# A change to a kernel

A Trainium2 kernel in raw Bass. Each change is traced through the code before it is run; then its result is given, and at the end why.

## The inputs

The reference program's inputs, by name, type and shape:

~~~text
x: float32 [3125, 64]
src: int32 [103125]
dst: int32 [103125]
edge_attr_32: float32 [103125, 32]
edge_attr_64: float32 [103125, 64]
edge_type_200: int32 [103125]
edge_weight: float32 [103125]
node_vec: float32 [3125]
L0_gnn_rel_emb: float32 [2, 200, 64]
L0_gnn_w_loop: float32 [2, 64, 64]
L0_gnn_w_fwd: float32 [2, 64, 64]
L0_gnn_w_bwd: float32 [2, 64, 64]
L1_gnn_msg_w1: float32 [2, 96, 64]
L1_gnn_msg_b1: float32 [2, 64]
L1_gnn_msg_w2: float32 [2, 64, 64]
L1_gnn_msg_b2: float32 [2, 64]
L1_gnn_upd_w1: float32 [128, 64]
L1_gnn_upd_b1: float32 [64]
L1_gnn_upd_w2: float32 [64, 64]
L1_gnn_upd_b2: float32 [64]
L2_gnn_init_w: float32 [64, 128]
L2_gnn_init_b: float32 [128]
L2_gnn_te_w1: float32 [128, 128]
L2_gnn_te_b1: float32 [128]
L2_gnn_te_w2: float32 [128, 128]
L2_gnn_te_b2: float32 [128]
L2_gnn_gat_w0: float32 [128, 256]
L2_gnn_att_src0: float32 [8, 32]
L2_gnn_att_dst0: float32 [8, 32]
L2_gnn_gat_b0: float32 [256]
L2_gnn_adj_w0: float32 [128, 256]
L2_gnn_adj_b0: float32 [256]
L2_gnn_bn_g0: float32 [256]
L2_gnn_bn_b0: float32 [256]
L2_gnn_gat_w1: float32 [256, 256]
L2_gnn_att_src1: float32 [8, 32]
L2_gnn_att_dst1: float32 [8, 32]
L2_gnn_gat_b1: float32 [256]
L2_gnn_adj_w1: float32 [256, 256]
L2_gnn_adj_b1: float32 [256]
L2_gnn_bn_g1: float32 [256]
L2_gnn_bn_b1: float32 [256]
L2_gnn_gat_w2: float32 [256, 128]
L2_gnn_att_src2: float32 [8, 16]
L2_gnn_att_dst2: float32 [8, 16]
L2_gnn_gat_b2: float32 [128]
L2_gnn_adj_w2: float32 [256, 128]
L2_gnn_adj_b2: float32 [128]
L2_gnn_bn_g2: float32 [128]
L2_gnn_bn_b2: float32 [128]
L2_gnn_out_w: float32 [128, 64]
L2_gnn_out_b: float32 [64]
L3_gnn_WQ: float32 [64, 64]
L3_gnn_bQ: float32 [64]
L3_gnn_WK: float32 [64, 64]
L3_gnn_bK: float32 [64]
L3_gnn_WE: float32 [64, 64]
L3_gnn_bE: float32 [64]
L3_gnn_WV: float32 [64, 64]
L3_gnn_bV: float32 [64]
~~~

## The kernel

This version passes the check below. Parts that the changes do not touch are left out, as marked.

~~~python
from contextlib import ExitStack
import numpy as np
import concourse.bass as bass
from concourse import mybir
F32 = mybir.dt.float32
I32 = mybir.dt.int32
BF16 = mybir.dt.bfloat16
ALU = mybir.AluOpType
ACT = mybir.ActivationFunctionType
AX = mybir.AxisListType
P = 128
N, E, DIM = 3125, 103125, 64
NB = -(-N // P)
NP = NB * P
GROUP = 4
GE = GROUP * P
PAIR = 2
BATCH = PAIR * GROUP
TURN_STEPS = 8
TURNS = -(-((E + NB * (P - 1)) // P) // (TURN_STEPS * BATCH))
STEPS = TURNS * TURN_STEPS
TILES = STEPS * BATCH
KT = -(-TILES // P)
# ... lines 24 to 27 left out
LEVELS = [(size, TURNS * sum(sizes.count(size) for sizes in SIZES)) for size in (8, 4, 2, 1)]
# ... lines 29 to 38 left out
HALF_REL = 100
HEADS = 8
PARTS = 3
RING, TWO = 4, 2
FAR = -1.0e30
CHUNK = 512
SPAN = 4
SPANS = [(b, min(SPAN, NB - b)) for b in range(0, NB, SPAN)]
ds = bass.ds
class Mem:
    pass
def build(nc, a, out):
    m = Mem()
    m.norms = 0
    with ExitStack() as ctx:
        def sb(name, shape, dt=F32):
            return ctx.enter_context(nc.sbuf_tensor(name, shape, dt))
        def dram(name, shape, dt=F32):
            return nc.dram_tensor(name, shape, dt, kind="Internal").ap()
        m.dst_rows = dram("dst_rows", [NTP, P])
        m.rel_rows = dram("rel_rows", [NTP, P])
# ... lines 60 to 65 stand in the diff
        m.node_count = dram("node_count", [NP, 1])
        m.node_start = dram("node_start", [NP, 1])
        m.x_table = dram("x_table", [NP, DIM])
        m.pre_table = dram("pre_table", [NP, 2 * DIM])
        m.xw_table = dram("xw_table", [NP, 272])
        m.xw_table2 = dram("xw_table2", [NP, 144])
        m.ident = sb("ident", [P, P])
        m.iota_row = sb("iota_row", [P, P])
        m.iota_col = sb("iota_col", [P, 1])
        m.ones = sb("ones", [P, P])
        m.src_i = sb("src_i", [P, NTP], I32)
        m.dst_l = sb("dst_l", [P, NTP])
        m.w_fwd = sb("w_fwd", [P, NTP])
        m.w_bwd = sb("w_bwd", [P, NTP])
        m.run_end = sb("run_end", [P, NTP])
        m.unsorted = sb("unsorted", [1, 1], I32)
        m.late = sb("late", [P, KT])
        m.blk_col = sb("blk_col", [P, KT])
        m.first_col = sb("first_col", [P, KT], I32)
        m.first_tab = sb("first_tab", [1, TURNS * TURN_BLOCKS], I32)
# ... lines 86 to 88 left out
        m.ps = [ctx.enter_context(nc.psum_tensor(f"bank{i}", [P, 512], F32)) for i in range(8)]
# ... lines 90 to 105 left out
        with ExitStack() as c:
            def cb(name, shape, dt=F32):
                return c.enter_context(nc.sbuf_tensor(name, shape, dt))
# ... lines 109 to 114 left out
            for layer in range(3):
                gat_tables(nc, m, a, layer, cur)
                gat_pass(nc, m, layer)
                gat_nodes(nc, m, a, layer, cur, nxt)
# ... lines 119 to 131 left out
class Stage:
    def __init__(self, nc, name):
        self.nc, self.name, self.stack, self.sems = nc, name, ExitStack(), []
    def sem(self, name):
        s = self.nc.alloc_semaphore(f"{self.name}_{name}")
        self.sems.append(s)
        return s
    def pair(self, name):
        return [self.sem(f"{name}_{q}") for q in range(2)]
    def sb(self, name, shape, dt=F32):
        return self.stack.enter_context(self.nc.sbuf_tensor(f"{self.name}_{name}", shape, dt))
    def pair_sb(self, name, shape, dt=F32):
        return [self.sb(f"{name}_{q}", shape, dt) for q in range(2)]
# ... lines 145 to 151 left out
def spread(ap, count):
    return ap.unsqueeze(2).to_broadcast([ap.shape[0], ap.shape[1], count])
def repeat(ap, count):
    return ap.unsqueeze(1).to_broadcast([ap.shape[0], count, ap.shape[1]])
def constants(nc, m):
    with Stage(nc, "const") as st:
        made = st.sem("const_made")
        zeroed = st.sem("ident_zeroed")
        with nc.Block() as block:
            @block.gpsimd
            def _(pool):
                pool.iota(m.iota_row[:, :], [[1, P]], base=0, channel_multiplier=0,
                          allow_small_or_imprecise_dtypes=True).then_inc(made, 1)
                pool.iota(m.iota_col[:, :], [[1, 1]], base=0, channel_multiplier=1,
# ... lines 166 to 173 left out
def group_tables(nc, m, a):
    with Stage(nc, "groups") as st:
        loaded, cast, counted, totals = st.sem("dst_loaded"), st.sem("dst_cast"), st.sem("counted"), st.sem("totals")
        step, idx_made, placed, turned = st.sem("step"), st.sem("ids_made"), st.sem("groups_placed"), st.sem("blocks_turned")
# ... lines 178 to 180 left out
        first = st.sb("first_edge", [P, NB + 1])
# ... lines 182 to 185 left out
        SEG = len(LEVELS) * NB
        count, begin = st.sb("count", [P, SEG]), st.sb("begin", [P, SEG])
# ... lines 188 to 193 left out
        ids, limit, offset = (slots[:, i, :] for i in range(3))
# ... lines 195 to 197 left out
        def tables():
            for tab, rows in ((m.block_tab, blk_ps), (m.first_tab, first_ps)):
                groups = tab[0:1, :].rearrange("o (t s) -> o t s", s=HALF_BLOCKS)
                for i, t in enumerate(range(0, 2 * TURNS, CUT)):
                    size = min(CUT, 2 * TURNS - t)
                    tiles = rows[i][0:1, 0:size * HALF].rearrange("o (t c) -> o t c", t=size)
                    at = 0
                    for r in range(HALF_TURN):
                        tile = r * BATCH
                        for z in SIZES[r]:
                            yield groups[:, t:t + size, at:at + 1], tiles[:, :, tile:tile + 1]
                            at, tile = at + 1, tile + z
        with nc.Block() as block:
# ... lines 211 to 215 left out
            def _(dve):
                n = [0]
                def then(ins):
                    n[0] += 1
                    ins.then_inc(step, 1)
                    dve.wait_ge(step, n[0])
# ... lines 222 to 282 left out
            def _(pe):
# ... lines 284 to 286 left out
                for t, rows in ((m.blk_col, blk_ps), (clip, first_ps)):
                    for k in range(KT):
                        at = k % GROUP * P
                        ins = pe.transpose(rows[k // GROUP][0:1, at:at + P], t[:, k:k + 1], m.ident[:, :])
                ins.then_inc(turned, 1)
def edge_columns(nc, m, a):
    with Stage(nc, "cols") as st:
        gathered = st.sem("edges_gathered")
        ready, turned, kept, wrote = st.sem("rows_ready"), st.sem("turned"), st.sem("kept"), st.sem("rows_written")
        step = st.sem("step")
# ... lines 297 to 299 left out
        src, dst, rel = (st.sb(n, [P, KT, P]) for n in ("src", "dst", "rel"))
        wf, wb, end, run = (st.sb(n, [P, KT, P]) for n in ("wf", "wb", "end", "run"))
        tmp = st.sb("tmp", [P, KT, P])
        count, counted = st.sb("count", [P, P]), st.sem("counted")
        COLUMNS = [(k, min(SPAN, KT - k)) for k in range(0, KT, SPAN)]
        with nc.Block() as block:
            @block.sync
            def _(sp):
                sp.wait_ge(ready, 1)
                for rows, tile in ((m.dst_rows, dst), (m.rel_rows, rel), (m.run_rows, run)):
                    sp.dma_start(rows.rearrange("(k p) e -> p k e", p=P), tile[:, :, :]).then_inc(wrote, 16)
# ... lines 311 to 325 left out
            def _(dve):
                n = [0]
                def then(ins):
                    n[0] += 1
                    ins.then_inc(step, 1)
                    dve.wait_ge(step, n[0])
# ... lines 332 to 394 left out
def sort_edges(nc, m, a):
    with Stage(nc, "sort") as st:
        loaded, cast, zeroed, cleared = st.sem("loaded"), st.sem("cast"), st.sem("zeroed"), st.sem("cleared")
        picked, spread_out, row_made, matched, earlier = (st.sem(s) for s in ("picked", "diagonal", "row", "matched", "earlier"))
# ... lines 399 to 409 left out
        diag, same, before = st.sb("diag", [ER, ER]), st.sb("same", [ER, ER]), st.sb("before", [ER, ER])
        base, total, within, new = (st.sb(s, [ER, 1]) for s in ("base", "total", "within", "new"))
# ... lines 412 to 417 left out
        with nc.Block() as block:
            @block.sync
            def _(sp):
                with sp.If(is_unsorted(sp, m) > 0):
# ... lines 422 to 428 left out
                    with sp.Fori(0, EC) as c:
                        sp.wait_ge(delivered, c + 1)
                        sp.dma_start(at32[:, :].unsqueeze(1), attr32[:, ds(c, 1), :]).then_inc(attr_in, 16)
                        sp.dma_start(at64[:, :].unsqueeze(1), attr64[:, ds(c, 1), :]).then_inc(attr_in, 16)
            @block.gpsimd
            def _(pool):
                def at(index):
                    return bass.IndirectOffsetOnAxis(ap=index, axis=0)
                with pool.If(is_unsorted(pool, m) > 0):
# ... lines 438 to 443 left out
                    with pool.Fori(0, EC) as c:
                        pool.wait_ge(picked, c * 2 + 2)
                        pool.sem_inc(passed, 1)
                        pool.indirect_dma_start(base[:, :], None, m.node_count, at(index[:, :])).then_inc(got, 16)
                        pool.wait_ge(renewed, c + 1)
                        pool.sem_inc(passed, 1)
                        pool.indirect_dma_start(m.node_count, at(index[:, :]), new[:, :], None).then_inc(counted, 16)
# ... lines 451 to 454 left out
                    with pool.Fori(0, EC) as c:
                        pool.wait_ge(chosen, c * 2 + 2)
                        pool.sem_inc(passed, 1)
                        pool.indirect_dma_start(base[:, :], None, m.node_start, at(index[:, :])).then_inc(found, 16)
# ... lines 459 to 461 left out
                        pool.indirect_dma_start(m.sorted_edges, at(pos_i[:, 0:1]), value[:, :], None).then_inc(rows_sent, 16)
                        pool.indirect_dma_start(m.sorted_attr_32, at(pos_i[:, 0:1]), at32[:, :], None).then_inc(attr_sent, 16)
                        pool.indirect_dma_start(m.sorted_attr_64, at(pos_i[:, 0:1]), at64[:, :], None).then_inc(attr_sent, 16)
# ... lines 465 to 468 left out
            def _(dve):
                with dve.If(is_unsorted(dve, m) > 0):
# ... lines 471 to 500 left out
                    with dve.Fori(0, EC) as c:
                        dve.wait_ge(delivered, c + 1)
                        dve.tensor_copy(index[:, :], edges[:, ds(c, 1), 1]).then_inc(chosen, 1)
                        dve.tensor_copy(value[:, :].unsqueeze(1), edges[:, ds(c, 1), :]).then_inc(chosen, 1)
# ... lines 505 to 518 left out
class Step:
# ... lines 520 to 525 left out
    def at(self, per, plus):
# ... lines 527 to 531 left out
    def of(self, ring):
        return self.r % ring
    def total(self, per, plus):
        return self.at(per * TURN_STEPS, per * self.r + plus)
    def count(self, per, plus):
        return self.at(per * (TURN_STEPS // RING), per * (self.r // RING) + plus)
    def before(self, weights, plus=0, lag=0):
        ahead, r = divmod(self.r - lag, TURN_STEPS)
        return self.at(sum(weights), sum(weights) * ahead + sum(weights[:r]) + plus)
    def loaded(self, weights):
        return self.at(sum(weights[self.q::RING]), sum(weights[self.q:self.r + 1:RING]))
# ... lines 543 to 546 left out
    def step(self):
        return ds(self.total(1, 0), 1)
def pipeline(eng, *parts):
    last = max(part[0] for part in parts)
    early = max([part[0] + part[2] for part in parts if len(part) > 2], default=0)
    head = -(-max(last, early) // TURN_STEPS) * TURN_STEPS
    def at(times):
        for t in times:
            for lag, part, *count in parts:
                if 0 <= t - lag < (count[0] if count else STEPS):
                    part(Step(None, t - lag))
    at(range(head))
    with eng.Fori(head // TURN_STEPS, TURNS) as turn:
        for r in range(TURN_STEPS):
            for lag, part, *count in parts:
                if not count:
                    part(Step(turn, r - lag))
    at(range(STEPS, STEPS + last))
def in_turn(first, second):
    for i in range(len(SPANS) + 1):
        if i < len(SPANS):
            first(i, *SPANS[i])
        if i:
            second(i - 1, *SPANS[i - 1])
def blocks_by_two(eng, part):
    with eng.Fori(0, NB // 2) as t:
        for q in range(2):
            part(t * 2 + q if q else t * 2, q)
    if NB % 2:
        part(NB - 1, 0)
def ring_sb(st, name, size, shape, dt=F32):
    return [st.sb(f"{name}_{q}", shape, dt) for q in range(size)]
def ring_sem(st, name, size):
    return [st.sem(f"{name}_{q}") for q in range(size)]
def wait_past(eng, sem, value):
    if not isinstance(value, int) or value > 0:
        eng.wait_ge(sem, value)
def blocks_of(nc, eng, m, n, with_last=False):
    more = BLOCKS_OF[n.r - 1] if with_last else 0
    groups = ds(n.before(BLOCKS_OF, -more), more + n.blocks)
    _, ids = nc.values_load_multi_w_load_instructions(m.block_tab[0:1, groups], engines=[eng.engine], min_val=0, max_val=NB - 1,
                                                        skip_runtime_bounds_check_because="group_tables makes them in range")
    return ids
class Gather:
    def __init__(self, nc, m, st, table, width):
        self.m, self.table = m, table
        self.rows = ring_sb(st, "rows", RING, [P, BATCH, width])
        self.index = ring_sb(st, "index", RING, [P, BATCH], I32)
        self.index_made = st.sem("index_made")
        self.gathered = ring_sem(st, "gathered", RING)
        self.passed = st.sem("passed")
    def bring_index(self, act):
        def part(n):
            wait_past(act, self.gathered[n.q], n.count(16 * BATCH, 0))
            act.activation(self.index[n.q][:, :], self.m.src_i[:, n.items()], ACT.Copy).then_inc(self.index_made, 1)
        return part
    def program(self, pool, used):
        def gather(n):
# ... lines 605 to 607 left out
            for j in range(BATCH):
                pool.indirect_dma_start(self.rows[n.q][:, j, :], None, self.table,
                                        bass.IndirectOffsetOnAxis(ap=self.index[n.q][:, j:j + 1], axis=0))\
                    .then_inc(self.gathered[n.q], 16)
        pipeline(pool, (0, gather))
    def wait(self, eng, n):
        eng.wait_ge(self.gathered[n.q], n.count(16 * BATCH, 16 * BATCH))
class Hot:
    def __init__(self, m, st, ring):
        self.m, self.ring = m, ring
        self.half = ring_sb(st, "hot_half", RING, [P, BATCH, P], BF16)
        self.full = ring_sb(st, "hot", ring, [P, BATCH, P])
        self.hot_in = ring_sem(st, "hot_in", RING)
# ... lines 621 to 623 left out
    def load(self, sp):
        def part(n):
            q = n.q
            sp.wait_ge(self.widened, n.total(1, 1))
            sp.dma_start(self.half[q][:, :, :].rearrange("p b e -> p (b e)").unsqueeze(1), self.m.edge_hots[:, n.step(), :])\
              .then_inc(self.hot_in[q], 16)
        return part
    def widen(self, act, summed, sums):
        def part(n):
            q = n.q
            act.wait_ge(self.hot_in[q], n.count(16, 16))
            wait_past(act, summed, n.before(sums, 0, self.ring - 1))
            act.activation(self.full[n.of(self.ring)][:, :, :], self.half[q][:, :, :], ACT.Copy).then_inc(self.widened, 1)
        return part
    def wait(self, eng, n):
        eng.wait_ge(self.widened, n.total(1, RING + 1))
def sum_groups(pe, n, hot, msg, banks, width, summed):
    for g, tiles in enumerate(n.groups):
        for j in tiles:
            ins = pe.matmul(place(banks, g, width), hot[:, j, :], msg[:, j, 0:width], start=j == tiles[0], stop=j == tiles[-1])
    ins.then_inc(summed, 1)
def add_groups(nc, dve, m, n, banks, width, added):
    for g, b in enumerate(blocks_of(nc, dve, m, n)):
        dve.wait_ge(added, n.before(BLOCKS_OF, g + 1))
        dst = m.acc[:, ds(b, 1), 0:width]
        dve.tensor_tensor(dst, dst, place(banks, g, width).unsqueeze(1), ALU.add).then_inc(added, 1)
def wait_added(eng, n, added):
    wait_past(eng, added, n.before(BLOCKS_OF, 1, 1))
def place(banks, g, width):
    each = CHUNK // width
    return banks[g // each][:, g % each * width:(g % each + 1) * width]
def compgcn_pass(nc, m, a, layer, table):
# ... lines 656 to 672 stand in the diff
            minus_row = st.sb("minus_row", [P, 1])
# ... lines 674 to 679 stand in the diff
            @block.gpsimd
            def _(pool):
                g.program(pool, comp_made)
            @block.sync
            def _(sp):
                def load_ids(n):
# ... lines 686 to 692 stand in the diff
                    sp.dma_start(dst[q][:, :], m.dst_rows[n.tiles(), :].rearrange("g e -> (g e)").partition_broadcast(P))\
                      .then_inc(dst_in[q], 16)
                def store_hots(n):
                    q = n.q
                    sp.wait_ge(hot_made, n.total(1, 1))
                    sp.dma_start(m.edge_hots[:, n.step(), :], half[n.q][:, :, :].rearrange("p b e -> p (b e)").unsqueeze(1))\
# ... lines 699 to 712 stand in the diff
                    q = n.q
                    act.wait_ge(dst_in[q], n.count(16, 16))
                    wait_past(act, dhot_out[q], n.count(16, 0))
                    act.activation(dhot[q][:, :], dst[q][:, :], ACT.Abs, bias=minus_row[:, 0:1]).then_inc(dst_far, 1)
                    act.wait_ge(dst_far, n.total(1, RING + 1))
                    act.activation(dhot[q][:, :], dhot[q][:, :], ACT.Relu, scale=-1.0, bias=m.ones[:, 0:1]).then_inc(dst_hot, 1)
                def widen(n):
# ... lines 720 to 730 stand in the diff
            @block.vector
# ... lines 732 to 739 stand in the diff
                    wait_past(dve, hot_out[n.q], n.count(16, 0))
# ... lines 741 to 771 stand in the diff
                    q = n.of(TWO)
# ... lines 773 to 779 stand in the diff
                    q = n.of(TWO)
                    if first:
                        pe.wait_ge(hot_wide, n.total(1, RING + 1))
                    else:
                        hot.wait(pe, n)
# ... lines 785 to 793 stand in the diff
        product, stored, written = st.sem("product"), st.sem("stored"), st.sem("written")
        w_agg, w_loop = st.sb("w_agg", [P, DIM]), st.sb("w_loop", [DIM, DIM])
        tall, tall_x = st.pair_sb("tall", [P, SPAN * P]), st.pair_sb("tall_x", [DIM, SPAN * P])
        agg_t, x_t, res = m.ps[0:2], m.ps[2:4], m.ps[4:6]
        with nc.Block() as block:
            @block.sync
            def _(sp):
                sp.dma_start(w_agg[0:DIM, :], a["L0_gnn_w_fwd"][layer]).then_inc(loaded, 16)
                sp.dma_start(w_agg[DIM:P, :], a["L0_gnn_w_bwd"][layer]).then_inc(loaded, 16)
                sp.dma_start(w_loop[:, :], a["L0_gnn_w_loop"][layer]).then_inc(loaded, 16)
                if layer == 0:
                    for i, (b, size) in enumerate(SPANS):
                        sp.wait_ge(stored, i + 1)
                        sp.dma_start(m.x_table[b * P:(b + size) * P, :].rearrange("(i p) d -> p i d", p=P), y[:, b:b + size, :])\
                          .then_inc(written, 16)
                    sp.wait_ge(written, 16 * len(SPANS))
            @block.vector
            def _(dve):
                for i, (b, size) in enumerate(SPANS):
                    dve.wait_ge(turned, i + 1)
                    if i >= 2:
# ... lines 815 to 840 left out
            def _(act):
                def keep(i, b, size):
# ... lines 843 to 845 left out
                    act.activation(tall[i % 2][:, 0:size * P], agg_t[i % 2][:, 0:size * P], ACT.Copy).then_inc(agg_kept, 1)
# ... lines 847 to 851 left out
def residual_norm(nc, m, y):
    with Stage(nc, f"norm{m.norms}") as st:
        m.norms += 1
        step, rooted = st.sem("step"), st.sem("rooted")
# ... lines 856 to 858 left out
        with nc.Block() as block:
            @block.vector
            def _(dve):
                n = [0]
                def then(ins):
                    n[0] += 1
                    ins.then_inc(step, 1)
                    dve.wait_ge(step, n[0])
# ... lines 867 to 877 left out
            def _(act):
                act.wait_ge(step, 7)
                act.activation(var[:, :], var[:, :], ACT.Sqrt).then_inc(rooted, 1)
def project_nodes(nc, m, name, parts, tile, table, table_width):
    width = DIM * len(parts)
    each = CHUNK // width
    with Stage(nc, name) as st:
# ... lines 885 to 887 left out
        tall = st.pair_sb("tall", [DIM, SPAN * P])
        turn_ps, res = m.ps[0:2], [m.ps[2:4], m.ps[4:6]]
        with nc.Block() as block:
            @block.sync
            def _(sp):
                for i, (weight, shift) in enumerate(parts):
                    part = slice(i * DIM, (i + 1) * DIM)
                    sp.dma_start(w[:, part], weight).then_inc(loaded, 16)
                    sp.dma_start(bias[:, part], shift.partition_broadcast(P)).then_inc(loaded, 16)
# ... lines 897 to 913 left out
            def _(pe):
# ... lines 915 to 920 left out
                def products(i, b, size):
# ... lines 922 to 924 left out
                    for k in range(size):
                        at = k % each * width
# ... lines 927 to 932 left out
            def _(act):
                for i, (b, size) in enumerate(SPANS):
# ... lines 935 to 937 left out
                    act.activation(tall[i % 2][:, 0:size * P], turn_ps[i % 2][0:DIM, 0:size * P], ACT.Copy).then_inc(kept, 1)
# ... lines 939 to 942 left out
def load_attr(nc, sp, m, attr, sorted_attr, tile, turned, loaded, *more):
    def load(source):
        def part(n):
            q = n.q
            _, firsts = nc.values_load_multi_w_load_instructions(m.first_tab[0:1, ds(n.before(BLOCKS_OF), n.blocks)],
                                                                 engines=[sp.engine], min_val=0, max_val=E - SIZES[n.r][-1] * P,
                                                                 skip_runtime_bounds_check_because="group_tables makes them in range")
            sp.wait_ge(turned, n.total(1, 1))
            for tiles, e in zip(n.groups, firsts):
                e = nc.s_assert_within(e, 0, E - len(tiles) * P, skip_runtime_bounds_check_because="group_tables limits them by group")
                sp.dma_start(tile[q][:, tiles.start:tiles.stop, :],
                             source[ds(e, len(tiles) * P), :].rearrange("(j p) d -> p j d", p=P)).then_inc(loaded[q], 16)
        return part
# ... lines 956 to 959 left out
def message_pass(nc, m, a):
    HID, ED = 2 * DIM, 32
    with Stage(nc, "msg") as st:
        g = Gather(nc, m, st, m.pre_table, HID)
        hot = Hot(m, st, TWO)
        w_zeroed, w_loaded, attr_loaded = st.sem("w_zeroed"), st.sem("w_loaded"), ring_sem(st, "attr_loaded", RING)
        turned, evacuated, edge_part = st.sem("turned"), st.sem("evacuated"), st.sem("edge_part")
        pre_made, msg_made = st.sem("pre"), st.sem("msg")
# ... lines 968 to 972 left out
        msg = st.pair_sb("msg_s", [P, BATCH, HID + 1])
        turn_ps, time_ps, edge_ps, sum_ps = m.ps[0], m.ps[1], [m.ps[2:4], m.ps[4:6]], m.ps[6:8]
# ... lines 975 to 979 left out
        EACH = CHUNK // (HID + 1)
# ... lines 981 to 987 left out
        with nc.Block() as block:
# ... lines 989 to 992 left out
            def _(sp):
# ... lines 994 to 1000 left out
                sp.dma_start(ang[:, 0:N], a["node_vec"].partition_broadcast(P)).then_inc(node_in, 16)
# ... lines 1002 to 1004 left out
                for tile, name in ((b_in, "init_b"), (b1, "te_b1"), (b2, "te_b2")):
                    sp.dma_start(tile[:, :], a["L2_gnn_" + name].unsqueeze(1)).then_inc(node_in, 16)
# ... lines 1007 to 1009 left out
            def _(act):
                def keep(n):
# ... lines 1012 to 1014 left out
                    act.activation(attr_t[q][:, :], turn_ps[:, 0:PAIR * P], ACT.Copy).then_inc(evacuated, 1)
                def rectify(n):
# ... lines 1017 to 1019 left out
                    act.activation(msg[q][:, :, 0:HID], pre[q][:, :, :], ACT.Relu).then_inc(msg_made, 1)
                def wave(n):
                    part = chunk_of(n)
                    act.wait_ge(angled, n.total(7, 7))
                    act.activation(rnd[:, part], ang[:, part], ACT.Sin).then_inc(sined, 1)
# ... lines 1025 to 1036 left out
            def _(dve):
                def preactivations(n):
                    q = n.of(TWO)
                    dve.wait_ge(edge_part, n.total(1, TWO + 1))
                    dve.wait_ge(msg_made, n.total(1, 1))
                    g.wait(dve, n)
                    for i in range(PAIR):
                        part = slice(i * GROUP, (i + 1) * GROUP)
# ... lines 1045 to 1047 left out
                def adds(n):
                    ids = blocks_of(nc, dve, m, n)
# ... lines 1050 to 1056 left out
                def angles(n):
                    part, done = chunk_of(n), n.total(7, 0)
# ... lines 1059 to 1074 left out
                for q in range(TWO):
                    dve.memset(msg[q][:, :, HID:HID + 1], 1.0).then_inc(msg_made, 1)
# ... lines 1077 to 1081 left out
            def _(pe):
# ... lines 1083 to 1097 left out
                def sums(n):
                    q = n.of(TWO)
                    hot.wait(pe, n)
                    pe.wait_ge(msg_made, n.total(1, TWO + 1))
                    for k, groups in enumerate(SHARES[n.r]):
                        s = sum(SUMS[:n.r]) + k - TWO
                        wait_past(pe, added, n.at(TURN_BLOCKS, upto[s] + 1 - (TURN_BLOCKS if s < 0 else 0)))
# ... lines 1105 to 1123 left out
def message_nodes(nc, m, a):
    with Stage(nc, "msg_nodes") as st:
# ... lines 1126 to 1132 left out
        y, both = st.sb("y", [P, NB, DIM]), st.sb("both", [P, NB, P])
# ... lines 1134 to 1144 left out
        with nc.Block() as block:
            @block.sync
            def _(sp):
                sp.dma_start(w2[:, :], a["L1_gnn_msg_w2"].rearrange("l i o -> (l i) o")).then_inc(loaded, 16)
                sp.dma_start(b2[:, :], a["L1_gnn_msg_b2"][0].partition_broadcast(P)).then_inc(loaded, 16)
                sp.dma_start(b2b[:, :], a["L1_gnn_msg_b2"][1].partition_broadcast(P)).then_inc(loaded, 16)
                sp.dma_start(w_u1[:, :], a["L1_gnn_upd_w1"]).then_inc(loaded, 16)
                sp.dma_start(w_u2[:, :], a["L1_gnn_upd_w2"]).then_inc(loaded, 16)
                sp.dma_start(b_u1[:, :], a["L1_gnn_upd_b1"].unsqueeze(1)).then_inc(loaded, 16)
                sp.dma_start(b_u2[:, :], a["L1_gnn_upd_b2"].partition_broadcast(P)).then_inc(loaded, 16)
# ... lines 1155 to 1219 left out
            def _(act):
                def keep(i, b, size):
# ... lines 1222 to 1224 left out
                    act.activation(tall[i % 2][:, 0:size * P], t_ps[i % 2][:, 0:size * P], ACT.Copy).then_inc(kept, 1)
                def keep_joined(i, b, size):
# ... lines 1227 to 1229 left out
                    act.activation(both_t[i % 2][:, 0:size * P], bt_ps[:, 0:size * P], ACT.Copy).then_inc(joined_kept, 1)
# ... lines 1231 to 1238 left out
def diffusion_embed(nc, m, a, cur):
    with Stage(nc, "embed") as st:
# ... lines 1241 to 1243 left out
        with nc.Block() as block:
# ... lines 1245 to 1248 left out
            def _(dve):
                for i, (b, size) in enumerate(SPANS):
                    dve.wait_ge(product, i + 1)
                    part = cur[:, 0, b * P:(b + size) * P]
                    dve.tensor_tensor(part, part, o_ps[i % 2][:, 0:size * P], ALU.add).then_inc(stored, 1)
            @block.scalar
            def _(act):
                for i, (b, size) in enumerate(SPANS):
# ... lines 1257 to 1259 left out
                    act.activation(tall[i % 2][:, 0:size * P], t_ps[i % 2][0:DIM, 0:size * P], ACT.Copy).then_inc(kept, 1)
# ... lines 1261 to 1283 left out
def activate(act, m, layer, cur, counted):
    ot = gat_shape(layer - 1)[1] // P
    def part(i, b, size):
# ... lines 1287 to 1291 left out
def gat_tables(nc, m, a, layer, cur):
    kt, c, wide, full, both = gat_columns(layer)
    width = HEADS * c
    with Stage(nc, f"gat_tab{layer}") as st:
        loaded, folded, padded, active = st.sem("loaded"), st.sem("folded"), st.sem("padded"), st.sem("active")
        product, kept, terms, written, step = (st.sem(s) for s in ("product", "kept", "terms", "written", "step"))
# ... lines 1298 to 1304 left out
        with nc.Block() as block:
            @block.sync
            def _(sp):
                for k in range(kt):
                    sp.dma_start(w[:, k, 0:width], a[f"L2_gnn_gat_w{layer}"][k * P:(k + 1) * P, :]).then_inc(loaded, 16)
# ... lines 1310 to 1319 left out
            def _(dve):
                n = [0]
                def then(ins):
                    n[0] += 1
                    ins.then_inc(step, 1)
                    dve.wait_ge(step, n[0])
                dve.memset(m.acc[:, :, 0:wide].rearrange("p b (h e) -> p b h e", h=HEADS)[:, :, :, c:c + 1], 1.0).then_inc(padded, 1)
                dve.wait_ge(loaded, 16 * (kt + 2))
                for k in range(kt):
                    for i in range(2):
                        at = width + HEADS * i
# ... lines 1331 to 1333 left out
                for b in range(NB):
                    dve.wait_ge(kept, b + 1)
                    dve.tensor_copy(m.acc[:, b, wide:both], m.ps[b % DEEP][:, width:width + 2 * HEADS]).then_inc(terms, 1)
# ... lines 1337 to 1340 left out
                for k in range(PARTS):
                    part = m.dst_parts[:, :, k, :]
# ... lines 1343 to 1371 left out
def gat_pass(nc, m, layer):
    _, c, wide, full, both = gat_columns(layer)
    ROWS, MOST = BATCH * HEADS, max(BLOCKS_OF)
    with Stage(nc, f"gat{layer}") as st:
        table = m.xw_table if c == 32 else m.xw_table2
        gather, hots = Gather(nc, m, st, table, full), Hot(m, st, RING)
        rows, hot = gather.rows, hots.full
        took, packed, turn_passed = st.sem("took"), st.sem("packed"), st.sem("turn_passed")
        runs_in, dhot_in = ring_sem(st, "runs_in", RING), ring_sem(st, "dhot_in", RING)
# ... lines 1381 to 1386 left out
        msg_made, summed = st.sem("msg_made"), st.sem("summed")
        msg = ring_sb(st, "msg_s", TWO, [P, BATCH, wide])
# ... lines 1389 to 1399 left out
        turn_ps, back_ps, pick_ps, row_ps, sum_ps, e_ps, own_ps = m.ps[0], m.ps[1], m.ps[2], m.ps[3], m.ps[4:6], m.ps[6], m.ps[7]
# ... lines 1401 to 1405 left out
        with nc.Block() as block:
# ... lines 1407 to 1410 left out
            def _(sp):
                def load_runs(n):
                    sp.wait_ge(scanned, n.total(1, 1))
                    sp.dma_start(runs[n.q][:, :], m.run_rows[n.tiles(), :]
                                 .unsqueeze(1).to_broadcast([BATCH, HEADS, P])).then_inc(runs_in[n.q], 16)
                def load_dhot(n):
                    q = n.q
                    sp.wait_ge(dst_rows, n.total(1, 1))
                    sp.dma_start(dhot[q][:, :].unsqueeze(1), m.dst_hots[:, n.step(), :]).then_inc(dhot_in[q], 16)
# ... lines 1420 to 1424 left out
            def _(act):
                def bring(n):
                    q = n.of(TWO)
                    ids = blocks_of(nc, act, m, n)
# ... lines 1429 to 1436 left out
                    act.activation(ends[q][:, :, HEADS:HEADS + 1], m.run_end[:, n.items()].unsqueeze(2), ACT.Copy).then_inc(flagged, 1)
                def pack(n):
                    gather.wait(act, n)
# ... lines 1440 to 1455 left out
            def _(dve):
# ... lines 1457 to 1478 left out
                def maxima(n):
                    q = n.of(TWO)
                    view = pick_ps[:, 0:BATCH * (HEADS + 1)].rearrange("p (b h) -> p b h", b=BATCH)
                    first = n.turn is None and n.total(1, 0) == 0
                    ids = blocks_of(nc, dve, m, n, not first)
# ... lines 1484 to 1530 left out
                def messages(n):
# ... lines 1532 to 1553 left out
                def adds_early(n):
                    ids = earlier or blocks_of(nc, dve, m, n)
# ... lines 1556 to 1558 left out
                def adds_late(n):
                    ids = earlier or blocks_of(nc, dve, m, n)
# ... lines 1561 to 1578 left out
            def _(pe):
# ... lines 1580 to 1614 left out
                def sums(half):
                    def part(n):
# ... lines 1617 to 1632 left out
def gat_nodes(nc, m, a, layer, cur, nxt):
# ... lines 1634 to 1637 left out
    with Stage(nc, f"gat_nodes{layer}") as st:
        loaded, step, inverted, staged = st.sem("loaded"), st.sem("step"), st.sem("inverted"), st.sem("staged")
# ... lines 1640 to 1752 left out
def attention_tables(nc, m, a):
    parts = [(a[f"L3_gnn_W{k}"], a[f"L3_gnn_b{k}"]) for k in "KVQ"]
    with Stage(nc, "att_tab") as st:
        kvq, rest, step = st.sb("kvq", [P, NB, 3 * DIM]), st.sb("rest", [P, NB, DIM]), st.sem("step")
# ... lines 1757 to 1767 left out
def attention_pass(nc, m, a):
# ... lines 1769 to 1771 left out
    with Stage(nc, "att") as st:
        g = Gather(nc, m, st, m.pre_table, 2 * DIM)
        hot = Hot(m, st, TWO)
# ... lines 1775 to 1778 left out
        msg_made, summed, added = st.sem("msg"), st.sem("summed"), st.sem("added")
# ... lines 1780 to 1786 left out
        msg = st.pair_sb("msg_s", [P, BATCH, DIM])
        turn_ps, e_ps, edge_ps, row_ps, sum_ps = m.ps[0], m.ps[1], m.ps[2:4], m.ps[4:6], m.ps[6:8]
        by_item = lambda bank: bank[:, :].rearrange("p (b d) -> p b d", d=DIM)
        powers = e_ps[:, 0:BATCH * HEADS]
        with nc.Block() as block:
# ... lines 1792 to 1795 left out
            def _(sp):
# ... lines 1797 to 1801 left out
                for i in range(2):
                    part = slice(i * DIM, (i + 1) * DIM)
# ... lines 1804 to 1822 left out
            def _(dve):
# ... lines 1824 to 1840 left out
                def messages(n):
# ... lines 1842 to 1847 left out
                def adds(n):
# ... lines 1849 to 1858 left out
            def _(pe):
# ... lines 1860 to 1875 left out
                def rows(n):
                    q = n.of(TWO)
                    ids = blocks_of(nc, pe, m, n)
# ... lines 1879 to 1886 left out
                def sums(n):
# ... lines 1888 to 1918 left out
    for step in range(STEPS):
# ... lines 1920 to 1934 left out
~~~

## The check

Each version is built for the chip and then run in the instruction-level simulator with its race detector on. The run must end, and the outputs must be finite and agree with the reference within bounds. A version can fail by a data race, a semaphore race, a deadlock, NaN or inf, wrong values, a read of memory that it has not written, or a refusal by the build. The simulator fills memory that was never written with NaN and refuses most reads of bytes that still belong to an earlier tile.

## Change 1, to the kernel above

~~~diff
--- before.py
+++ after.py
@@ -60,6 +60,7 @@
         m.run_rows = dram("run_rows", [NTP, P])
         m.edge_hots = dram("edge_hots", [P, STEPS, BATCH * P], BF16)
         m.dst_hots = dram("dst_hots", [P, STEPS, BATCH * P], BF16)
+        m.next_rows = dram("next_rows", [P, STEPS, BATCH * DIM])
         m.sorted_edges = dram("sorted_edges", [E, 4], I32)
         m.sorted_attr_32 = dram("sorted_attr_32", [E, 32])
         m.sorted_attr_64 = dram("sorted_attr_64", [E, DIM])
@@ -656,17 +657,20 @@
     first = layer == 0
     with Stage(nc, f"gcn{layer}") as st:
         g = Gather(nc, m, st, table, DIM)
-        rel_loaded, ids_loaded = st.sem("rel_loaded"), ring_sem(st, "ids_loaded", RING)
-        rel_hot, rel_rows = st.sem("rel_hot"), st.sem("rel_rows")
+        rel_in = ring_sem(st, "rel_in", RING)
         comp_made, msg_made = st.sem("comp"), st.sem("msg")
         summed, added = st.sem("summed"), st.sem("added")
-        rel = st.sb("rel", [HALF_REL, DIM])
-        ids = ring_sb(st, "ids", RING, [HALF_REL, BATCH * P])
-        rhot = st.pair_sb("rhot", [HALF_REL, BATCH * P])
         msg = st.pair_sb("msg_s", [P, BATCH, 2 * DIM])
-        rel_ps, sum_ps, iota = m.ps[0:2], m.ps[2:4], m.ps[6][:, 0:P]
-        comp = [m.ps[4 + q][:, :].rearrange("p (b d) -> p b d", b=BATCH) for q in range(TWO)]
+        sum_ps, comp, iota = m.ps[4:6], m.ps[6][:, :].rearrange("p (b d) -> p b d", b=BATCH), m.ps[7][:, 0:P]
         if first:
+            rel_loaded, rel_hot, rel_rows = st.sem("rel_loaded"), st.sem("rel_hot"), st.sem("rel_rows")
+            taken, next_out = st.sem("taken"), ring_sem(st, "next_out", RING)
+            rel = st.sb("rel", [HALF_REL, 2 * DIM])
+            ids, rhot = ring_sb(st, "ids", RING, [HALF_REL, BATCH * P]), st.pair_sb("rhot", [HALF_REL, BATCH * P])
+            coming = ring_sb(st, "coming", RING, [P, BATCH, DIM])
+            rel_ps = [m.ps[2 * q:2 * q + 2] for q in range(TWO)]
+            EACH = CHUNK // (2 * DIM)
+            rel_at = lambda q, i, l: rel_ps[q][i][:, :].rearrange("p (b d) -> p b d", b=EACH)[:, :, l * DIM:(l + 1) * DIM]
             iota_put, negated, hot_made, hot_wide = st.sem("iota_put"), st.sem("negated"), st.sem("hot_made"), st.sem("hot_wide")
             dst_in, dst_far, dst_hot = ring_sem(st, "dst_in", RING), st.sem("dst_far"), st.sem("dst_hot")
             hot_out, dhot_out = ring_sem(st, "hot_out", RING), ring_sem(st, "dhot_out", RING)
@@ -674,6 +678,7 @@
             half, wide = ring_sb(st, "hot_half", RING, [P, BATCH, P], BF16), ring_sb(st, "hot", TWO, [P, BATCH, P])
             dst, dhot = ring_sb(st, "dst", RING, [P, BATCH * P]), ring_sb(st, "dhot", RING, [P, BATCH * P], BF16)
         else:
+            coming = ring_sb(st, "coming", RING, [P, BATCH, DIM])
             hot = Hot(m, st, TWO)
             wide = hot.full
         with nc.Block() as block:
@@ -686,7 +691,7 @@
                     q = n.q
                     sp.wait_ge(rel_hot, n.total(1, 1))
                     sp.dma_start(ids[q][:, :], m.rel_rows[n.tiles(), :].rearrange("g e -> (g e)")
-                                 .partition_broadcast(HALF_REL)).then_inc(ids_loaded[q], 16)
+                                 .partition_broadcast(HALF_REL)).then_inc(rel_in[q], 16)
                 def load_dst(n):
                     q = n.q
                     sp.wait_ge(dst_far, n.total(1, 1))
@@ -699,14 +704,23 @@
                       .then_inc(hot_out[n.q], 16)
                     sp.wait_ge(dst_hot, n.total(1, 1))
                     sp.dma_start(m.dst_hots[:, n.step(), :], dhot[q][:, :].unsqueeze(1)).then_inc(dhot_out[q], 16)
-                sp.dma_start(rel[:, :], a["L0_gnn_rel_emb"][layer, 0:HALF_REL, :]).then_inc(rel_loaded, 16)
+                    sp.wait_ge(taken, n.total(1, 1))
+                    sp.dma_start(m.next_rows[:, n.step(), :], coming[q][:, :, :].rearrange("p b d -> p (b d)").unsqueeze(1))\
+                      .then_inc(next_out[q], 16)
+                def load_rows(n):
+                    q = n.q
+                    sp.wait_ge(comp_made, n.total(1, 1))
+                    sp.dma_start(coming[q][:, :, :].rearrange("p b d -> p (b d)").unsqueeze(1), m.next_rows[:, n.step(), :])\
+                      .then_inc(rel_in[q], 16)
                 if first:
+                    for l in range(2):
+                        sp.dma_start(rel[:, l * DIM:(l + 1) * DIM], a["L0_gnn_rel_emb"][l, 0:HALF_REL, :]).then_inc(rel_loaded, 16)
                     pipeline(sp, (0, load_ids), (0, load_dst), (3, store_hots))
                     for q in range(RING):
-                        sp.wait_ge(hot_out[q], 16 * len(range(q, STEPS, RING)))
-                        sp.wait_ge(dhot_out[q], 16 * len(range(q, STEPS, RING)))
+                        for out in (hot_out[q], dhot_out[q], next_out[q]):
+                            sp.wait_ge(out, 16 * len(range(q, STEPS, RING)))
                 else:
-                    pipeline(sp, (0, load_ids), (0, hot.load(sp)))
+                    pipeline(sp, (0, load_rows), (0, hot.load(sp)))
             @block.scalar
             def _(act):
                 def edge_to_dst(n):
@@ -720,11 +734,17 @@
                     act.wait_ge(hot_made, n.total(1, 1))
                     wait_past(act, summed, n.total(1, -1))
                     act.activation(wide[n.of(TWO)][:, :, :], half[n.q][:, :, :], ACT.Copy).then_inc(hot_wide, 1)
+                def take(n):
+                    act.wait_ge(rel_rows, n.total(1, 1))
+                    wait_past(act, next_out[n.q], n.count(16, 0))
+                    for i in range(TWO):
+                        ins = act.activation(coming[n.q][:, i * EACH:(i + 1) * EACH, :], rel_at(n.of(TWO), i, 1), ACT.Copy)
+                    ins.then_inc(taken, 1)
                 if first:
                     act.sem_inc(dst_far, RING)
                     act.sem_inc(hot_wide, RING)
                     act.wait_ge(negated, 1)
-                    pipeline(act, (0, g.bring_index(act)), (0, edge_to_dst), (1, widen))
+                    pipeline(act, (0, g.bring_index(act)), (0, edge_to_dst), (1, take), (1, widen))
                 else:
                     hot.start(act)
                     pipeline(act, (0, g.bring_index(act)), (2, hot.widen(act, summed, ONCE)))
@@ -732,8 +752,8 @@
             def _(dve):
                 def relation_hot(n):
                     q = n.of(TWO)
-                    dve.wait_ge(ids_loaded[n.q], n.count(16, 16))
-                    dve.wait_ge(rel_rows, n.total(1, 1))
+                    dve.wait_ge(rel_in[n.q], n.count(16, 16))
+                    wait_past(dve, rel_rows, n.total(1, -1))
                     dve.tensor_scalar(rhot[q][:, :], ids[n.q][:, :], m.iota_col[0:HALF_REL, 0:1], None, ALU.is_equal)\
                         .then_inc(rel_hot, 1)
                 def edge_hot(n):
@@ -741,31 +761,39 @@
                     dve.wait_ge(hot_wide, n.total(1, 1))
                     dve.tensor_tensor(half[n.q][:, :, :], repeat(iota, BATCH), spread(m.dst_l[:, n.items()], P), ALU.is_equal)\
                         .then_inc(hot_made, 1)
+                def compose(n):
+                    wait_past(dve, msg_made, n.total(2, 0))
+                    g.wait(dve, n)
+                    if first:
+                        dve.wait_ge(taken, n.total(1, 1))
+                        for i in range(TWO):
+                            part = slice(i * EACH, (i + 1) * EACH)
+                            ins = dve.tensor_tensor(comp[:, part, :], g.rows[n.q][:, part, :], rel_at(n.of(TWO), i, 0), ALU.mult)
+                    else:
+                        dve.wait_ge(rel_in[n.q], n.count(16, 16))
+                        ins = dve.tensor_tensor(comp, g.rows[n.q][:, :, :], coming[n.q][:, :, :], ALU.mult)
+                    ins.then_inc(comp_made, 1)
                 def messages(n):
                     q = n.of(TWO)
-                    dve.wait_ge(rel_rows, n.total(1, TWO + 1))
-                    g.wait(dve, n)
-                    dve.tensor_tensor(comp[q], g.rows[n.q][:, :, :],
-                                      rel_ps[q][:, :].rearrange("p (b d) -> p b d", b=BATCH), ALU.mult)\
-                        .then_inc(comp_made, 1)
+                    compose(n)
                     dve.wait_ge(comp_made, n.total(1, RING + 1))
                     wait_past(dve, summed, n.total(1, -1))
                     for i, w in ((0, m.w_fwd), (1, m.w_bwd)):
-                        dve.tensor_tensor(msg[q][:, :, i * DIM:(i + 1) * DIM], comp[q],
+                        dve.tensor_tensor(msg[q][:, :, i * DIM:(i + 1) * DIM], comp,
                                           spread(w[:, n.items()], DIM), ALU.mult).then_inc(msg_made, 1)
                 def adds(n):
                     dve.wait_ge(summed, n.total(1, 1))
                     add_groups(nc, dve, m, n, [sum_ps[n.of(TWO)]], 2 * DIM, added)
                 dve.memset(m.acc[:, :, :], 0.0).then_inc(added, 1)
-                dve.sem_inc(rel_hot, RING)
                 dve.sem_inc(comp_made, RING)
                 if first:
+                    dve.sem_inc(rel_hot, RING)
                     dve.tensor_copy(iota, m.iota_row[:, :]).then_inc(iota_put, 1)
                     dve.tensor_single_scalar(minus_row[:, :], m.iota_col[:, :], -1.0, ALU.mult).then_inc(negated, 1)
                     dve.wait_ge(iota_put, 1)
                     pipeline(dve, (0, relation_hot), (0, edge_hot), (1, messages), (3, adds))
                 else:
-                    pipeline(dve, (0, relation_hot), (1, messages), (3, adds))
+                    pipeline(dve, (1, messages), (3, adds))
             @block.tensor
             def _(pe):
                 def relation_rows(n):
@@ -773,7 +801,8 @@
                     pe.wait_ge(rel_hot, n.total(1, RING + 1))
                     pe.wait_ge(comp_made, n.total(1, RING - 1))
                     for j in range(BATCH):
-                        ins = pe.matmul(rel_ps[q][:, j * DIM:(j + 1) * DIM], rhot[q][:, j * P:(j + 1) * P], rel[:, :],
+                        at = j % EACH * 2 * DIM
+                        ins = pe.matmul(rel_ps[q][j // EACH][:, at:at + 2 * DIM], rhot[q][:, j * P:(j + 1) * P], rel[:, :],
                                         start=True, stop=True)
                     ins.then_inc(rel_rows, 1)
                 def sums(n):
@@ -785,9 +814,11 @@
                     pe.wait_ge(msg_made, n.total(2, 2))
                     wait_added(pe, n, added)
                     sum_groups(pe, n, wide[q], msg[q], [sum_ps[q]], 2 * DIM, summed)
-                pe.sem_inc(rel_rows, TWO)
-                pe.wait_ge(rel_loaded, 16)
-                pipeline(pe, (0, relation_rows), (2, sums))
+                if first:
+                    pe.wait_ge(rel_loaded, 32)
+                    pipeline(pe, (0, relation_rows), (2, sums))
+                else:
+                    pipeline(pe, (2, sums))
 def compgcn_nodes(nc, m, a, layer, x, y):
     with Stage(nc, f"gcn_nodes{layer}") as st:
         loaded, turned, agg_kept, x_kept = st.sem("loaded"), st.sem("turned"), st.sem("agg_kept"), st.sem("x_kept")
~~~

### Trace

1. The hunks, in order.
   - Build: adds `m.next_rows`, DRAM [128, STEPS, 512] fp32.
   - Pass header: `rel_in` replaces `ids_loaded`. `sum_ps` moves to banks 4–5, `comp` becomes the single bank 6 and `iota` moves to bank 7. In layer 0, `rel` becomes [100, 128] and `rel_ps` takes banks 0–1 and 2–3. `taken`, `next_out` and the `coming` ring are new. Layer 1 keeps only `coming`.
   - SP: `store_hots` also stores `coming`; `load_rows` replaces `load_ids` in layer 1; `rel` is loaded in two halves.
   - ACT: `take` at lag 1.
   - DVE: `relation_hot` waits change; `compose` is new; priming of `rel_hot` moves under `first`.
   - PE: matmuls of 128 columns; priming of `rel_rows` is gone; layer 1 runs only `sums`.

2. Constants. `(E + NB*(P-1))//P` is 106300//128 = 830, so TURNS = ceil(830/64) = 13, STEPS = 104, BATCH = 8. EACH = 512//128 = 4. Tiles j = 0..3 go to `rel_ps[q][0]` at 0, 128, 256, 384, and j = 4..7 to `rel_ps[q][1]`. Each output stays in one 2 KiB bank. Every matmul has `start=True, stop=True` and nothing accumulates across them, so clearing the bank's bits loses no data. `rel_at(q, i, l)` is [128, 4, 64], matching `part` of `comp`, `g.rows` and `coming`.

3. Operand legality. Layer 0 `compose` takes `g.rows` from SBUF and `rel_at` from PSUM, one PSUM input, with fp32 output into PSUM. The Trainium skill's PSUM page allows VectorE at most one PSUM tensor input, and this has one. `messages` takes `comp` from PSUM and `w` from SBUF. Layer 1 `compose` has two SBUF inputs that both start at partition 0. `take` is a ScalarE read of PSUM into SBUF. All are legal.

4. Can PE overwrite `rel_ps[q]` while ACT or DVE still reads it? `relation_rows(n)` has `pe.wait_ge(comp_made, n.total(1, RING - 1))`, that is n+3, with `dve.sem_inc(comp_made, RING)` giving 4. At n=0 it needs 3, at n=1 it needs 4, at n=2 it needs 5, so `compose(0)` is done; at n=50 it needs 53, so composes 0..48 are done. `compose(n-2)` itself waited `taken >= n-1`, so `take(n-2)` is done too. Both readers of the slot are covered.

5. Can ACT and DVE meet in one bank? `compose(n)` waits `taken` n+1, so `take(n)` precedes it. `take(n+1)` uses the other pair of banks, and `take(n+2)` needs `rel_rows` n+3, which needs `compose(n)`. Banks 4–5 are written by PE and read by DVE under `summed` and `wait_added`; banks 6 and 7 are touched by DVE only. No collision is left.

6. Does losing the priming of `rel_rows` break a count? `take` waits n+1 with no prime: `relation_rows(n)` is finished. `relation_hot` waits n-1: at n=0 and n=1 `wait_past` skips, and at n=2 it waits 1, so `relation_rows(0)` has released `rhot[0]`. At n=103 it waits 102, so matmuls through 101 are finished. `compose` has no wait of its own on `rel_rows`; it inherits it through `taken`, which follows ACT's wait. `relation_rows` waits `rel_hot` n+5 against a prime of 4, still present in layer 0. The counts agree.

7. `comp` went from two banks to one. `compose(n)` waits `msg_made` 2n: at n=1 the value is 2, both products of step 0. The products wait `comp_made` n+5, counting the last of the two `tensor_tensor` instructions. Does the last stand for the first? The two are equal in size on one VectorE queue, and the skill's PSUM page calls that queue strict FIFO and has engine-attached updates fire on completion; the VectorE page says the next operation waits for the pipe to empty unless it is not held. Both outputs start in the same PSUM quadrant; completion of the second before the first is not what a FIFO pipe of equal work gives. The same reasoning serves the two activations under `taken`. Some residue of doubt about the detector remains, but no printed line contradicts it.

8. The `coming` ring in layer 0. `take(n)` waits `next_out[n.q]` at `n.count(16, 0)`: for n=4 that is 16, the store of step 0; for n=103 it is 16·25 = 400, the 25 earlier stores of slot 3. Each store waits `taken` n+1. At the end SP waits 16·26 on every `next_out[q]`, so all 104 stores have landed in DRAM before layer 0's block ends. Layer 1 reads `m.next_rows` afterwards, with every step and column written.

9. Layer 1. `load_rows(n)` waits `comp_made` n+1 against the prime of 4: n=4 needs `compose(0)`, which read slot 0. `compose(n)` waits `rel_in[n.q]` at 16 more per use. The next load of the slot is only issued after that compose, so one semaphore never has two loads in flight. PE no longer waits on `rel_loaded` or `rel_hot` or raises `rel_rows`, and no remaining layer 1 line uses them; the uncalled functions are never evaluated.

10. Does `take` close a cycle? At trip t, ACT runs `edge_to_dst(t)`, `take(t-1)`, `widen(t-1)`; `take` needs PE's `relation_rows(t-1)`, which needs DVE's `relation_hot(t-1)` and `compose(t-3)`, both of DVE trip t-1 or earlier. DVE's `messages(t-1)` needs ACT's `take(t-1)`, which stands before `widen`. The earlier `widen(t-2)` needs sums through t-4, run at PE trip t-2. SP at trip t stores step t-3, needing `take` of ACT trip t-2, and that needs `next_out` of step t-7, stored at SP trip t-4. `edge_to_dst(t)` needs `load_dst(t)`, behind SP trip t-1 whose `taken` wait is for step t-4. DVE's `adds(t-3)` needs PE's `sums(t-3)` of trip t-1. Every dependency points backwards or to an earlier item of the same trip; the first trips have the primes.

11. Remaining shapes. `rel` is filled by two DMAs on `rel_loaded`, and PE waits the full 32, so no partial count is trusted. The column order l = 0, 1 matches `rel_at(..., 0)` for this layer and `rel_at(..., 1)` for the stored one. The DMA views are both [128, 1, 512], as used for the hots. `iota` in bank 7 is written by `tensor_copy` before `dve.wait_ge(iota_put, 1)`.

12. Space. Layer 0 gains about 8.25 KiB per partition, for a pass of about 89 KiB from its printed buffers: ids 16, dst 16, and eight others near 8 each, less small ones below. Layer 1 shrinks by about 16 KiB. The persistent total is partly in left-out lines and cannot be formed; nothing printed brings it near 208 KiB.

13. Weighing. No certain fault was met. The riskiest new access is `take` reading `rel_ps` beside PE and DVE; it is closed by `dve.wait_ge(taken, n.total(1, 1))` inside `compose`, together with PE's wait on `comp_made`. The lesser doubts are the single increment for two instructions and the unseen SBUF total. The forecast is a pass.

Verdict before the run: it passes the check (chance of passing: 88 in 100).

### Result

The version passed the check. It also gave the right result on a Trainium2 chip.

## Why change 1 passed

A near version failed with a data race:

~~~text
PsumBankConflict: PSUM bank conflict (core 0): DVE READ(bank0) and the earlier Activation READ(bank0) both use PSUM bank 0, partitions 0-31, and nothing orders them: the earlier instruction is Activation instruction #7 and engine DVE is only synchronized with Activation instructions through #1.
Prior Instruction I-1430 : ACT Activation wait:S[gcn0_rel_rows]>=1 out=[dt.float32@gcn0_coming_0_set:[[512, 128], [1, 256]]] in=[dt.float32@bank0_set+64:[[512, 128], [128, 4], [1, 64]], 0, 1, 0] func=ActivationFunctionType.Copy 
[cut]
~~~

From that version to this one:

~~~diff
--- before.py
+++ after.py
@@ -766,5 +766,5 @@
                     g.wait(dve, n)
                     if first:
-                        dve.wait_ge(rel_rows, n.total(1, 1))
+                        dve.wait_ge(taken, n.total(1, 1))
                         for i in range(TWO):
                             part = slice(i * EACH, (i + 1) * EACH)
@@ -801,5 +801,4 @@
                     pe.wait_ge(rel_hot, n.total(1, RING + 1))
                     pe.wait_ge(comp_made, n.total(1, RING - 1))
-                    wait_past(pe, taken, n.total(1, -1))
                     for j in range(BATCH):
                         at = j % EACH * 2 * DIM
~~~

The easiest break was the new `take`: ACT reads the `l = 1` columns of `rel_ps` while `compose` on DVE reads the `l = 0` columns of the same banks. The PSUM page decides it: two engines on one bank and 32-partition quadrant collide, reads against reads and disjoint columns included.

The line that keeps it right is `dve.wait_ge(taken, n.total(1, 1))`. `taken` rises with the second `activation` of `take(n)`, so DVE opens the pair only after ACT has left it. In the near version DVE waited `rel_rows` there, the same event that releases ACT (`wait:S[gcn0_rel_rows]>=1`). Nothing then ordered the two readers, and the message names an unordered DVE read and ACT read of bank 0.

Removing PE's `wait_past(pe, taken, ...)` is safe. `relation_rows(n)` waits `comp_made` n+3 over a prime of 4, so `compose(n-2)` is done, and that compose itself waited for `take(n-2)`. Banks of the two parities differ, and `take(n+2)` needs `relation_rows(n+2)`, which needs `compose(n)`, so no later `take` meets a compose on its pair.

The other new path also holds: all 104 stores to `m.next_rows` are awaited on `next_out` before layer 0's SP block ends, and layer 1 reads them afterwards.

The trace in hindsight. The forecast was right. Step 5 decided it, with `compose(n)` waiting `taken` n+1; step 4 closed PE's overwrite through the same chain.

Step 12 is false at "eight others near 8 each": there are seven (gathered rows, `msg`, `rhot`, `coming`, `half`, `wide`, `dhot`). With `ids` and `dst` at 16 KiB each, that gives 88 KiB plus small buffers, which does fit its total of about 89.

Step 12 also rested on left-out persistent buffers; the build settles that space suffices. Step 7 left a doubt about one increment standing for two instructions; the simulator's pass settles it for the checker, and the chip's right result shows no harm there in that run.

To carry over. When a second engine starts reading a PSUM bank that another engine already reads, check that one reader waits for the other's completion, not merely for the common producer; disjoint columns of the same bank and quadrant do not help.
